# A change to a kernel

A Trainium2 kernel in raw Bass for eight cores. Each change is traced through the code before it is run; then its result is given, and at the end why.

## The inputs

From the reference program:

~~~python
kernel_name = 'mk_sandwich_d1_jaxref_4096_2f9baf'
~~~

The reference program's inputs, by name, type and shape, before any split over the cores:

~~~text
L0_attn_hidden_states: float32 [1, 8192, 4096]
L0_attn_up_w: float32 [1024, 4096]
L0_attn_gate_w: float32 [1024, 4096]
L0_attn_local_point: float32 [1024]
L0_attn_local_approx_output: float32 [4096, 1024]
L0_attn_fuse_weight: float32 [4096, 1024, 6]
L0_attn_discount_factor: float32 [6]
L0_attn_ffn_gate_w: float32 [9984, 4096]
L0_attn_ffn_up_w: float32 [9984, 4096]
L0_attn_ffn_down_w: float32 [4096, 9984]
L0_ffn_W_base: float32 [4096, 4096]
L0_ffn_b_base: float32 [4096]
L0_ffn_W_router: float32 [8, 4096]
L0_ffn_A: float32 [8, 16, 4096]
L0_ffn_B: float32 [8, 4096, 16]
~~~

## The kernel

This version passes the check below. Parts that the changes do not touch are left out, as marked.

~~~python
import numpy as np
import concourse.bass as bass
import concourse.mybir as mybir
from concourse.bass_utils import run_bass_kernel_spmd
F32 = mybir.dt.float32
BF16 = mybir.dt.bfloat16
AF = mybir.ActivationFunctionType
ALU = mybir.AluOpType
AX = mybir.AxisListType
T_CORE = 1024
NT = 512
HC = 32
SC = 8
D = 4096
# ... lines 15 to 17 left out
M3, M4, M1, M5, M2, M6, M7 = range(7)
BANK_OF = (BE, GA, AL, BE, GA, DE, AL)
ADDS = (False, False, False, True, True, False, True)
T1, T5, T2, T6, T7 = range(5)
# ... lines 22 to 25 left out
N_Q = 39
N_CAT = 24
N_PAIR = N_CAT + N_Q
N_PASS = 5
PASS_PAIRS = (13, 13, 13, 12, 12)
PASS_START = (0, 13, 26, 39, 51)
HP = 16
G_D = 2 * N_Q
N_G = G_D + N_PASS * HP
HB_N = 8
HB_ROWS = 6
KB = 1024
def build_core_program():
# ... lines 39 to 41 left out
    x_in = din("x_in", [T_CORE, D])
# ... lines 43 to 49 left out
    w_b_p = din("w_b_p", [HB_N * 4, 128, 8 * NT])
    bb_bc = din("bb_bc", [128, D])
    w_rT = din("w_rT", [D, 8])
    a_T = din("a_T", [D, 128])
    b_fl = din("b_fl", [128, D])
    ident_d = din("ident_c", [128, 128])
    esel_d = din("esel_c", [8, 128])
    out_hbm = nc.dram_tensor("out", [T_CORE, D], F32, kind="ExternalOutput").ap()
    def scratch(name, shape, dtype=F32):
        return nc.dram_tensor(name, shape, dtype, kind="Internal").ap()
# ... lines 60 to 66 stand in the diff
    def at(name, off, shape, dtype=F32):
        return nc.alloc_sbuf_tensor_at(name, shape, dtype, offset=base + int(off))
    ident = at("ident_sb", 0, [128, 128])
    identb = at("identb_sb", 512, [128, 128], BF16)
    esel_sb = at("esel_sb", 1792, [8, 128])
    lncol = at("lncol", 2336, [128, 32])
    nlp_sb = at("nlp_sb", 2592, [128, SC])
    rat_sb = at("rat_sb", 2624, [128, 6])
    df_sb = at("df_sb", 2656, [128, 6])
    lp_sb = at("lp_sb", 2688, [128, SC])
    X0 = 2.75 * KB
    XQ = {}
    for name, i in (("00", 0), ("11", 1), ("01", 2), ("10", 3)):
        XQ[name] = at("XQ" + name, X0 + 16 * KB * i, [128, 16 * NT], BF16)
    raw = [[at("raw%d%d" % (b, h), X0 + (32 + 16 * b + 8 * h) * KB, [128, 4096], BF16)
            for h in range(2)] for b in range(2)]
    R0 = X0 + 64 * KB
    XS = [at("XS%d" % i, R0 + 16 * KB * i, [128, 16 * NT], BF16) for i in range(5)]
    W0 = R0 + 80 * KB
    ws = [at("ws%d" % i, W0 + o * KB, [128, 2048], BF16) for i, o in enumerate((0, 4, 16, 20, 24))]
    raw_first = at("raw_first", W0 + 8 * KB, [128, 4096], BF16)
# ... lines 88 to 95 stand in the diff
    slots = [at("slot%d" % i, o, [128, 13 * NT], BF16) for i, o in enumerate(slot_at)]
    acc = [at("acc0", W0 + 8 * KB, [128, 4 * NT]), at("acc1", W0 + 36 * KB, [128, 4 * NT])]
    s0w = [at("s0w%d" % i, W0 + 8 * KB * i, [128, HC * 128], BF16) for i in range(3)]
    d_sb = at("d_sb", W0 + 24 * KB, [128, NT])
    dk_sb = at("dk_sb", W0 + 26 * KB, [128, NT])
    ta_sb = at("ta_sb", W0 + 28 * KB, [128, NT])
    tb_sb = at("tb_sb", W0 + 30 * KB, [128, NT])
    CB = [at("CB%d" % i, o, [128, 7 * NT], BF16)
          for i, o in enumerate((W0 + 32 * KB, W0 + 39 * KB, W0 + 46 * KB, R0 + 64 * KB))]
    t6_sb = at("t6_sb", W0 + 53 * KB, [128, 2 * NT], BF16)
    ws_first = at("ws_first", W0 + 55 * KB, [128, 2048], BF16)
    s0x = at("s0x", R0 + 72 * KB, [128, HC * 128], BF16)
    xraw = [at("xraw%d" % i, R0 + 16 * KB * i, [128, D]) for i in range(3)]
# ... lines 109 to 135 stand in the diff
        n = shape[1] * (2 if dtype == BF16 else 4)
        off8[0] += (n + 63) // 64 * 64
        return t
    lg_fm = base8("lg_fm", [8, T_CORE])
    h_sb = base8("h_sb", [128, T_CORE])
    wfm_sb = base8("wfm_sb", [8, T_CORE])
# ... lines 142 to 152 left out
    PB = [nc.alloc_psum_tensor("P%d" % i, [128, 512], F32) for i in range(8)]
    def sem(name):
        return nc.alloc_semaphore(name)
    const_in, bar = sem("const_in"), sem("bar")
    x1_in = [sem("x1_in%d" % i) for i in range(3)]
    s0w_in = [sem("s0w_in%d" % i) for i in range(3)]
    s0x_in = sem("s0x_in")
    raw_in = [[sem("raw_in%d%d" % (b, h)) for h in range(2)] for b in range(2)]
    rawf_in = sem("rawf_in")
    cat_out = [sem("cat_out%d" % i) for i in range(4)]
    t6_out = sem("t6_out")
    h_out = sem("h_out")
    slot_in = [sem("slot_in%d" % i) for i in range(9)]
    acc_in = [sem("acc_in0"), sem("acc_in1")]
# ... lines 167 to 174 stand in the diff
    wb_in = [[sem("wb_in%d%d" % (b, i)) for i in range(4)] for b in range(2)]
    bf_in = [sem("bf_in0"), sem("bf_in1")]
    bias_in = [sem("bias_in0"), sem("bias_in1")]
    f_out = [sem("f_out%d" % i) for i in range(8)]
    x9_in = [sem("x9_in0"), sem("x9_in1")]
    f9_in = [sem("f9_in0"), sem("f9_in1")]
    o9_out = [sem("o9_out0"), sem("o9_out1")]
    v0, v1, v0s, vxs = sem("v0"), sem("v1"), sem("v0s"), sem("vxs")
    vw, ve, vl, v6, v7, v8, v9 = (sem("vw"), sem("ve"), sem("vl"), sem("v6"), sem("v7"),
                                  sem("v8"), sem("v9"))
    a0, a1, a0s, ac, ag, al_, a6, a7, a9 = (
        sem("a0"), sem("a1"), sem("a0s"), sem("ac"), sem("ag"), sem("al"), sem("a6"), sem("a7"),
        sem("a9"))
    p1, p0s, pm, pl, plt, p6, p7, p8 = (sem("p1"), sem("p0s"), sem("pm"), sem("pl"), sem("plt"),
                                        sem("p6"), sem("p7"), sem("p8"))
# ... lines 190 to 193 left out
    def xl_block(tt, c0, nch):
        q = XQ[QUARTER[2 * (c0 // 16) + tt // 4]]
        t0 = (tt % 4) * 128
        return q[:, :].rearrange("p (c t) -> p c t", c=16)[:, c0 % 16:c0 % 16 + nch, t0:t0 + 128]
# ... lines 198 to 227 left out
    def cat_all(b):
        return 16 * CAT_BUF.count(b)
    def v0n(s, op, n):
        return v_len * s + V_AT[op, n]
    def pmn(g, i):
        return 7 * g + i + 1
    def vwn(g, j):
        return 5 * g + j + 1
# ... lines 236 to 249 left out
    def ven(g, op):
        return E_START[g] + E_OPS[kind(g)].index(op) + 1
    def agn(g, k):
        if g < G_D:
            return 4 * (g // 2) + k
        return 4 * N_Q + 2 * (g - G_D) + k
# ... lines 256 to 259 left out
    def slot_count(seq):
        return 16 * (seq // 9 + 1)
    def acc_loads(g):
# ... lines 263 to 270 stand in the diff
    def group(pe, out, pairs):
        inst = None
        for i, (l, r) in enumerate(pairs):
            inst = pe.matmul(out, l, r, start=(i == 0), stop=(i == len(pairs) - 1),
                             skip_group_check=True)
        return inst
    def pe_norm_in(pe, tt):
        pe.wait_ge(a1, a1s(tt, 2))
        for r in range(4):
# ... lines 280 to 284 left out
            inst = None
            pbb = PB[2 * r + 1][:, :].bitcast(BF16)
            for j in range(8):
                c = 8 * r + j
                inst = pe.transpose(pbb[:, j * 128:(j + 1) * 128],
# ... lines 290 to 308 left out
        for tt in range(4):
# ... lines 310 to 332 left out
    def pe_groups(pe):
        for g in range(N_G):
# ... lines 335 to 337 left out
            for i in range(7):
# ... lines 339 to 368 left out
                inst = None
                for k in range(m):
                    inst = pe.matmul(bank[BANK_OF[i]][:, :], wt[:, o + k * 128:o + (k + 1) * 128],
                                     x[:, k * NT:(k + 1) * NT], start=(k == 0 and not ADDS[i]),
                                     stop=(k == m - 1), skip_group_check=True)
                inst.then_inc(pm, 1)
    def raw_first_count(g):
        return raw_count(g) - (16 if g % 2 == 0 else 0)
    def bank_free(pe, g, b):
        k = kind(g)
        if b == BE:
            pe.wait_ge(ve, ven(g, "c00"))
# ... lines 381 to 384 left out
        else:
            pe.wait_ge(ve, ven(g, "c10" if k in ("up", "add") else "w2"))
            if k == "gate":
                pe.wait_ge(ag, agn(g, 2))
# ... lines 389 to 400 stand in the diff
                for i in range(2):
                    c = (2 * i + tt // 4) * NT + (tt % 4) * 128
                    inst = pe.transpose(PB[4 + r][:, (2 * j + i) * 128:(2 * j + i + 1) * 128],
# ... lines 404 to 448 stand in the diff
            group(pe, PB[n][0:8, :], [(wr8[:, hc * 8:(hc + 1) * 8], xl(hc, n))
                                      for hc in range(HC)]).then_inc(p7, 1)
            group(pe, PB[2 + n][:, :], [(asb8[:, hc * 128:(hc + 1) * 128], xl(hc, n))
                                        for hc in range(HC)]).then_inc(p7, 1)
        pe.wait_ge(v7, 3)
        inst = None
        for tt in range(8):
            inst = pe.transpose(PB[0][:, tt * 8:(tt + 1) * 8], lg_fm[0:8, tt * 128:(tt + 1) * 128],
                                ident[0:8, 0:8])
        inst.then_inc(p7, 1)
        pe.wait_ge(v7, 17)
        for tt in range(8):
            inst = pe.transpose(PB[tt // 4][0:8, (tt % 4) * 128:(tt % 4 + 1) * 128],
                                wtm_sb[:, tt * 8:(tt + 1) * 8], ident[:, :])
        inst.then_inc(p7, 1)
        pe.wait_ge(v7, 19)
        for n in range(2):
            pe.matmul(PB[2 + n][:, :], esel_sb[:, :], wfm_sb[0:8, n * NT:(n + 1) * NT],
                      start=True, stop=True, skip_group_check=True).then_inc(p7, 1)
    BLOCKS = [(c, tt) for c in range(HB_ROWS) for tt in range(8)]
    BLOCKS += [(c, tt) for tt in range(8) for c in range(HB_ROWS, HB_N)]
    BLOCK_AT = {b: j for j, b in enumerate(BLOCKS)}
# ... lines 471 to 477 stand in the diff
            b = c % 2
            if j >= 8:
                pe.wait_ge(v8, v8n(*BLOCKS[j - 8], 1))
            pb = PB[j % 8][:, :]
            t0 = (tt % 4) * 128
            for hc in range(HC):
                if tt == 0 and hc % 8 == 0:
                    pe.wait_ge(wb_in[b][hc // 8], 16 * (c // 2 + 1))
                pe.matmul(pb, xl(hc, tt // 4)[:, t0:t0 + 128], wbk[b][:, hc * NT:(hc + 1) * NT],
                          start=(hc == 0), stop=False, skip_group_check=True)
            if tt == 0:
                pe.wait_ge(bf_in[b], 16 * (c // 2 + 1))
            pe.matmul(pb, hw_sb[:, tt * 128:(tt + 1) * 128], bfl8[b][:, :], start=False, stop=True,
                      skip_group_check=True).then_inc(p8, 1)
# ... lines 492 to 518 left out
        for tt in range(8):
# ... lines 520 to 525 left out
    def sums(v, buf, done, n0):
        def part(i):
            return buf[:, i * NT:(i + 1) * NT]
        v.tensor_tensor(part(S6), part(B00), part(B01), ALU.add).then_inc(done, 1)
        v.tensor_tensor(part(S7), part(B10), part(B11), ALU.add).then_inc(done, 1)
        v.tensor_tensor(part(S1), part(B00), part(B11), ALU.add).then_inc(done, 1)
        v.wait_ge(done, n0 + 1)
        v.tensor_tensor(part(S3), part(B01), part(B11), ALU.subtract).then_inc(done, 1)
        v.wait_ge(done, n0 + 2)
        v.tensor_tensor(part(S4), part(B10), part(B00), ALU.subtract).then_inc(done, 1)
    def x_sums(v, i):
        x, y, op = (("01", "11", ALU.subtract), ("10", "00", ALU.subtract), ("00", "11", ALU.add),
                    ("00", "01", ALU.add), ("10", "11", ALU.add))[i]
        v.tensor_tensor(XS[i][:, :], XQ[x][:, :], XQ[y][:, :], op).then_inc(vxs, 1)
    def dve_up_gate(v):
        for s in range(SC):
            if 3 <= s < 7:
                x_sums(v, s - 3)
# ... lines 544 to 551 stand in the diff
                    v.scalar_tensor_tensor(dk_sb[:, :], tb_sb[:, :], THD, d_sb[:, :], ALU.is_le,
                                           ALU.mult).then_inc(v0s, 1)
                elif op == "t1":
                    v.wait_ge(p0s, p0n(s, n, 0))
                    v.wait_ge(a0s, a0n(s, n, A_T0))
                    v.scalar_tensor_tensor(ta_sb[:, :], up, rat_sb[:, 0:1], d_sb[:, :], ALU.mult,
                                           ALU.mult).then_inc(v0s, 1)
                elif op in ("t2", "t4"):
# ... lines 560 to 563 left out
                    v.scalar_tensor_tensor(tb_sb[:, :], ta_sb[:, :], rat_sb[:, m - 1:m],
                                           d_sb[:, :], ALU.mult, ALU.mult).then_inc(v0s, 1)
# ... lines 566 to 583 left out
    def weight_sum(v, g, j):
        m = 16 if g < G_D else PASS_PAIRS[(g - G_D) // HP]
        n = m * 128
        lo = raw_first if g == 0 else raw[g % 2][0]
        hi = raw[g % 2][1]
        a00, a11 = lo[:, 0:n], lo[:, n:2 * n]
        a01, a10 = hi[:, 0:n], hi[:, n:2 * n]
        x, y, op = ((a00, a11, ALU.add), (a00, a01, ALU.add), (a10, a11, ALU.add),
                    (a10, a00, ALU.subtract), (a01, a11, ALU.subtract))[j]
        if j == T1:
            if g == 0:
                v.wait_ge(rawf_in, 16)
            else:
                v.wait_ge(raw_in[g % 2][0], raw_first_count(g))
        if j == T5:
            v.wait_ge(raw_in[g % 2][1], raw_count(g))
        if g > 0:
            v.wait_ge(pm, pmn(g - 1, (M1, M5, M2, M6, M7)[j]))
        to = ws_first if g == 0 and j == T1 else ws[j]
        v.tensor_tensor(to[:, 0:n], x, y, op).then_inc(vw, 1)
# ... lines 604 to 610 stand in the diff
            if k in ("set", "add"):
                buf = acc[g % 2]
                out = {i: buf[:, i * NT:(i + 1) * NT] for i in range(4)}
            gq = {i: G[:, i * NT:(i + 1) * NT] for i in range(4)}
            nxt = g + 1 < N_G
            v.wait_ge(ac, g + 1)
            v.wait_ge(pm, pmn(g, M4))
            v.tensor_tensor(u_sb[:, :], c3_sb[:, :], ga, ALU.add).then_inc(ve, 1)
            v.wait_ge(pm, pmn(g, M1))
# ... lines 620 to 627 stand in the diff
                v.wait_ge(acc_in[g % 2], acc_loads(g))
                v.wait_ge(ve, ven(g, "w"))
                v.tensor_tensor(w_sb[:, :], w_sb[:, :], out[3], ALU.add).then_inc(ve, 1)
            if nxt:
                weight_sum(v, g + 1, T5)
            if k == "up":
                v.wait_ge(pm, pmn(g, M5))
# ... lines 635 to 637 left out
                else:
                    v.wait_ge(cat_out[1], cat_all(1))
                v.tensor_tensor(HB[:, B01 * NT:(B01 + 1) * NT], gq[1], be, ALU.mult).then_inc(ve, 1)
            if k == "add":
                v.wait_ge(pm, pmn(g, M5))
                v.tensor_tensor(out[1], be, out[1], ALU.add).then_inc(ve, 1)
            if nxt:
                weight_sum(v, g + 1, T2)
            v.wait_ge(pm, pmn(g, M2))
            v.wait_ge(ve, ven(g, "w3" if k == "add" else "w"))
# ... lines 648 to 657 left out
            v.wait_ge(pm, pmn(g, M6))
            v.wait_ge(ve, ven(g, "w2"))
            if k == "gate":
                if g > 0:
                    v.wait_ge(ve, ven(g - 1, "h11"))
                v.tensor_tensor(gq[3], w_sb[:, :], de, ALU.add).then_inc(ve, 1)
            elif k == "up":
                v.tensor_tensor(w_sb[:, :], w_sb[:, :], de, ALU.add).then_inc(ve, 1)
                v.wait_ge(ve, ven(g, "c11"))
                v.wait_ge(ag, agn(g, 3))
                v.tensor_tensor(HB[:, B11 * NT:(B11 + 1) * NT], gq[3], w_sb[:, :],
                                ALU.mult).then_inc(ve, 1)
            else:
                if k == "set" and g >= G_D + 2:
                    v.wait_ge(acc_out[g % 2], acc_stores(g - 2))
                elif g == G_D:
                    v.wait_ge(ve, ven(G_D - 1, "S4"))
                elif k == "set":
                    v.wait_ge(h_out, 16 * N_Q)
                v.tensor_tensor(out[3], w_sb[:, :], de, ALU.add).then_inc(ve, 1)
# ... lines 678 to 683 stand in the diff
                v.tensor_tensor(s_sb[:, :], s_sb[:, :], out[0], ALU.add).then_inc(ve, 1)
                v.wait_ge(ve, ven(g, "s3"))
            if k == "gate":
                v.tensor_tensor(gq[0], s_sb[:, :], be, ALU.subtract).then_inc(ve, 1)
            elif k == "up":
                v.tensor_tensor(s_sb[:, :], s_sb[:, :], be, ALU.subtract).then_inc(ve, 1)
                v.wait_ge(ve, ven(g, "c00"))
                v.wait_ge(ag, agn(g, 4))
                v.tensor_tensor(HB[:, B00 * NT:(B00 + 1) * NT], gq[0], s_sb[:, :],
                                ALU.mult).then_inc(ve, 1)
                v.wait_ge(ve, ven(g, "h00"))
                sums(v, HB, ve, ven(g, "h00"))
# ... lines 696 to 760 stand in the diff
        def per_token(t):
            return t[:, :].unsqueeze(2).broadcast_to([128, 8, 8])
        for n in range(2):
            v.wait_ge(p7, 2 * n + 1)
            v.tensor_copy(lg_fm[:, n * NT:(n + 1) * NT], PB[n][0:8, :]).then_inc(v7, 1)
            v.wait_ge(p7, 2 * n + 2)
            v.tensor_copy(h_sb[:, n * NT:(n + 1) * NT], PB[2 + n][:, :]).then_inc(v7, 1)
        v.wait_ge(p7, 5)
        v.tensor_copy(lg_tm[:, :], PB[0][:, 0:64]).then_inc(v7, 1)
# ... lines 770 to 774 left out
        v.scalar_tensor_tensor(msk_sb[:, :], d1_sb[:, :], -1e30, lg_tm[:, :], ALU.mult,
                               ALU.add).then_inc(v7, 1)
# ... lines 777 to 800 left out
    def dve_base(v):
        def block(c, tt):
# ... lines 803 to 816 left out
            v.tensor_tensor(to, PB[j % 8][:, :], bias8[c % 2][:, :], ALU.add).then_inc(v8, 1)
            v.wait_ge(v8, v8n(c, tt, 1))
            o = (8 * tt + c) * 6
            v.bn_stats(bns8[:, o:o + 6], to).then_inc(v8, 1)
        def statistics(tt):
            m = mv8[:, 8 * tt:8 * tt + 8]
            v.wait_ge(v8, v8n(HB_N - 1, tt, 2))
            v.bn_aggr(m[:, 0:2], bns8[:, 48 * tt:48 * tt + 48]).then_inc(v9, 1)
            v.wait_ge(v9, v9s(tt, 1))
            v.tensor_scalar(m[:, 2:3], m[:, 1:2], EPS, None, ALU.add).then_inc(v9, 1)
            v.wait_ge(v9, v9s(tt, 2))
            v.reciprocal(m[:, 3:4], m[:, 2:3]).then_inc(v9, 1)
# ... lines 829 to 834 stand in the diff
            v.wait_ge(a9, 2 * tt + 2)
            v.tensor_tensor(fin[b][:, :], fin[b][:, :], y9[b][:, :], ALU.add).then_inc(v9, 1)
        for c, tt in BLOCKS:
# ... lines 838 to 840 left out
            if c == HB_N - 1:
                statistics(tt)
        total(7)
    def vector_program(v):
        v.wait_ge(const_in, CONSTS * 16)
        v.tensor_scalar(nlp_sb[:, :], lp_sb[:, :], -1.0, None, ALU.mult).then_inc(v0, 1)
        v.tensor_copy(identb[:, :], ident[:, :]).then_inc(v0, 1)
        v.tensor_scalar(rat_sb[:, 0:1], df_sb[:, 0:1], -1.0, None, ALU.mult).then_inc(v0, 1)
# ... lines 849 to 857 left out
    def act_norm_in(s_):
        s_.wait_ge(v0, 4)
        s_.activation(rat_sb[:, :], rat_sb[:, :], AF.Exp).then_inc(a0, 1)
        def normed(tt):
            b = tt % 2
            s_.wait_ge(v1, v1s(tt, 11))
            s_.activation(mv1[b][:, 4:5], mv1[b][:, 3:4], AF.Sqrt).then_inc(a1, 1)
            s_.wait_ge(v1, v1s(tt, 12))
            if tt >= 2:
                s_.wait_ge(p1, 4 * (tt - 1))
            s_.activation(xb1[b][:, :], xraw[tt % 3][:, :], AF.Identity, bias=mv1[b][:, 5:6],
                          scale=mv1[b][:, 4:5]).then_inc(a1, 1)
        normed(0)
        for tt in range(8):
# ... lines 872 to 877 left out
    def act_up_gate(s_):
        for s in range(SC):
            for n in range(2):
# ... lines 881 to 885 left out
                s_.activation(d_sb[:, :], gate, AF.Identity,
                              bias=nlp_sb[:, s:s + 1]).then_inc(a0s, 1)
                if s + n > 0:
                    s_.wait_ge(a0s, a0n(s, n, 0))
                s_.activation(tb_sb[:, :], gate, AF.Abs,
                              bias=nlp_sb[:, s:s + 1]).then_inc(a0s, 1)
# ... lines 892 to 903 left out
    def act_groups(s_):
        s_.wait_ge(v0s, v0n(SC - 1, "t6", 1))
        s_.wait_ge(a0s, a0n(SC, 0, 0))
        for g in range(N_G):
# ... lines 908 to 940 left out
            if last:
                q = p + 1 if g >= G_D else 0
                if q < N_PASS:
                    for i in range(7):
# ... lines 945 to 949 left out
                        if q == 0:
                            s_.wait_ge(pm, pmn(g, (0, M3, M4, M1, M5, M2, M6)[i]))
                        else:
                            s_.wait_ge(pm, pmn(g, i - 2))
                        load_block(s_, q, i)
            if g >= G_D and hp == 4 and p + 1 < N_PASS:
                load_block(s_, p + 1, 0)
                load_block(s_, p + 1, 1)
    def load_block(e, q, i):
        m, q0 = PASS_PAIRS[q], PASS_START[q]
        seq = slot_seq(q, i)
# ... lines 961 to 1002 stand in the diff
    def act_out(s_):
        for tt in range(8):
            b = tt % 2
# ... lines 1006 to 1014 stand in the diff
        act_up_gate(s_)
        act_groups(s_)
# ... lines 1017 to 1021 left out
    def sync_program(sp):
# ... lines 1023 to 1026 left out
        for tt in range(8):
            if tt >= 3:
                sp.wait_ge(a1, a1s(tt - 3, 2))
            sp.dma_start(xraw[tt % 3][:, :],
                         x_in[tt * 128:(tt + 1) * 128, :]).then_inc(x1_in[tt % 3], 16)
        for s in range(SC):
            for j in range(3):
                sp.wait_ge(v0s, v0n(s, "c%d" % j, 1))
                k = (3 * s + j) * NT
                sp.dma_start(hx[:, :, k:k + NT].rearrange("i p t -> p i t"),
                             CB[CAT_BUF[3 * s + j]][:, :].rearrange("p (i t) -> p i t", i=7)).then_inc(
                                 cat_out[CAT_BUF[3 * s + j]], 16)
            sp.dma_start(lx[:, s * T_CORE:(s + 1) * T_CORE], t6_sb[:, :]).then_inc(t6_out, 16)
        for b in range(4):
            sp.wait_ge(cat_out[b], cat_all(b))
        sp.wait_ge(t6_out, 16 * SC)
        for q in range(N_Q):
            sp.wait_ge(ve, ven(2 * q + 1, "S4"))
            k = (N_CAT + q) * NT
            sp.dma_start(hx[:, :, k:k + NT].rearrange("i p t -> p i t"),
                         HB[:, :].rearrange("p (i t) -> p i t", i=7)).then_inc(h_out, 16)
# ... lines 1048 to 1091 stand in the diff
        def rows_in(tt):
            sp.dma_start(fin[tt % 2][:, 0:HB_ROWS * NT],
# ... lines 1094 to 1099 stand in the diff
            for tt in range(8):
                sp.wait_ge(v8, v8n(c, tt, 1))
                sp.dma_start(sc_f[tt][:, c * NT:(c + 1) * NT],
                             fin[1][:, tt * NT:(tt + 1) * NT]).then_inc(f_out[tt], 16)
            bias(c + 2)
# ... lines 1105 to 1108 left out
        rows_in(0)
        for tt in range(1, 8):
            sp.wait_ge(f_out[tt], 16 * HB_ROWS)
# ... lines 1112 to 1118 stand in the diff
                first_rows_in(tt + 2)
                sp.wait_ge(o9_out[tt % 2], 16 * (tt // 2 + 1))
                rows_in(tt + 2)
        sp.wait_ge(o9_out[0], 64)
        sp.wait_ge(o9_out[1], 64)
    def store_acc(sp, g):
        sp.wait_ge(ve, ven(g, "c00"))
# ... lines 1126 to 1136 stand in the diff
            if seq == 3:
                gp.dma_start(s0x[:, :], w_gate_p[1]).then_inc(s0x_in, 16)
                continue
            if seq > 3:
                prev = 0 if seq == 6 else seq - 3
                gp.wait_ge(p0s, p0n(prev // 2, 1, prev % 2))
            gp.dma_start(s0w[s0_buf(seq)][:, :],
                         (w_up_p, w_gate_p)[seq % 2][seq // 2]).then_inc(s0w_in[s0_buf(seq)], 16)
# ... lines 1145 to 1152 stand in the diff
            for h in range(2):
                if g < G_D:
                    n, src = 4096, w_ff_p[g][:, h * 4096:(h + 1) * 4096]
                else:
                    p, hp = (g - G_D) // HP, (g - G_D) % HP
# ... lines 1158 to 1160 left out
                if g > 0 or h > 0:
                    gp.dma_start(raw[g % 2][h][:, 0:n], src).then_inc(raw_in[g % 2][h], 16)
        for hp in range(HP):
# ... lines 1164 to 1190 stand in the diff
        block.tensor(tensor_program)
        block.vector(vector_program)
        block.scalar(scalar_program)
# ... lines 1194 to 1270 left out
~~~

## The check

Each version is built for the chip and then run in the instruction-level simulator with its race detector on. The run must end, and the outputs must be finite and agree with the reference within bounds. A version can fail by a data race, a semaphore race, a deadlock, NaN or inf, wrong values, a read of memory that it has not written, or a refusal by the build. The simulator fills memory that was never written with NaN and refuses most reads of bytes that still belong to an earlier tile. The race detector takes semaphore waits and drains, with what follows from them, as order. Queue order serves between TensorE's matmuls and transposes, except in the row-tile case below; on another engine it does not order a compute instruction's write after an earlier compute instruction's read, whatever the distance. It also counts as data races, when nothing orders them, two engines on one PSUM bank and 32-partition quadrant, reads included; two matmuls from different row tiles of one tiling mode into one bank and quadrant; and two Pool instructions in which different Q7 cores both read or both write the same 16 partitions, the cores being counted from each operand's start partition. A wait on an engine's compute instruction covers its earlier compute instructions. Most reads of SBUF or PSUM bytes last written under another tensor's name are refused, padding included.

## Change 1, to the kernel above

~~~diff
--- before.py
+++ after.py
@@ -60,7 +60,6 @@
     hx = scratch("hx", [7, 128, N_PAIR * NT], BF16)
     lx = scratch("lx", [128, SC * T_CORE], BF16)
     sc_p = scratch("sc_p", [HP, 128, 4 * NT])
-    sc_a = scratch("sc_a", [8, 128, D])
     sc_x2 = scratch("sc_x2", [8, 128, D])
     sc_f = scratch("sc_f", [8, 128, D])
     base = (nc.sbuf_base + 63) // 64 * 64
@@ -88,8 +87,8 @@
     G = at("G_sb", W0 + 8 * KB, [128, 4 * NT])
     c3_sb = at("c3_sb", W0 + 28 * KB, [128, NT])
     u_sb = at("u_sb", W0 + 30 * KB, [128, NT])
-    w_sb = at("w_sb", W0 + 32 * KB, [128, NT])
-    s_sb = at("s_sb", W0 + 34 * KB, [128, NT])
+    w_sb = at("w_sb", W0 + 59 * KB, [128, NT])
+    s_sb = at("s_sb", W0 + 32 * KB, [128, NT])
     HB = at("HB", W0 + 36 * KB, [128, 7 * NT], BF16)
     slot_at = (W0 + 45 * KB, R0, R0 + 13 * KB, R0 + 26 * KB, X0 + 16 * KB, X0, R0 + 39 * KB,
                R0 + 52 * KB, R0 + 65 * KB)
@@ -109,27 +108,28 @@
     xb1 = [at("xb1%d" % i, R0 + (48 + 8 * i) * KB, [128, D], BF16) for i in range(2)]
     bns1 = [at("bns1%d" % i, R0 + (64 + i) * KB, [128, 48]) for i in range(2)]
     mv1 = [at("mv1%d" % i, R0 + (66 + i) * KB, [128, 8]) for i in range(2)]
-    lxs = [at("lxs0", slot_at[8], [128, 4 * T_CORE], BF16),
-           at("lxs1", slot_at[0], [128, 4 * T_CORE], BF16)]
-    wl = [at("wl%d" % b, X0 + (32 + 16 * b) * KB, [128, 2 * SC * 128], BF16) for b in range(2)]
-    rtm = [at("rtm%d" % b, X0 + (36 + 16 * b) * KB, [128, 2048]) for b in range(2)]
-    bns = at("bns", W0, [128, 8 * HP * 6])
-    mv = at("mv", W0 + 4 * KB, [128, 16])
-    a_tm = [at("a_tm%d" % b, R0 + (64 + 16 * b) * KB, [128, D]) for b in range(2)]
-    xm = [at("xm%d" % b, R0 + (96 + 16 * b) * KB, [128, D]) for b in range(2)]
-    xlnb = [at("xlnb%d" % b, R0 + (48 + 8 * b) * KB, [128, D], BF16) for b in range(2)]
-    bns6 = [at("bns6%d" % b, W0 + (58 + b) * KB, [128, 48]) for b in range(2)]
-    mv6 = at("mv6", W0 + 60 * KB, [128, 16])
-    asb8 = at("asb8", R0 + 32 * KB, [128, HC * 128], BF16)
-    wr8 = at("wr8", R0 + 40 * KB, [128, HC * 8], BF16)
+    lxs = [at("lxs0", X0 + 56 * KB, [128, 4 * T_CORE], BF16),
+           at("lxs1", X0 + 8 * KB, [128, 4 * T_CORE], BF16)]
+    wl = [at("wl%d" % b, X0 + (32 + 4 * b) * KB, [128, 2 * SC * 128], BF16) for b in range(2)]
+    lacc = [at("lacc0", X0 + 40 * KB, [128, 4 * NT]), at("lacc1", X0, [128, 4 * NT])]
+    a_all = at("a_all", R0, [128, 8 * D])
+    bns = at("bns", W0 + 59.5 * KB, [128, 8 * 8 * 6])
+    mv = at("mv", W0 + 58.25 * KB, [128, 16])
+    xm_at = [X0 + 16 * KB, X0 + 32 * KB] + [R0 + 16 * i * KB for i in range(6)]
+    xm = [at("xm%d" % i, o, [128, D]) for i, o in enumerate(xm_at)]
+    xlnb = [at("xlnb%d" % i, o, [128, D], BF16) for i, o in enumerate(xm_at)]
+    bns6 = [at("bns6%d" % b, W0 + (58.5 + 0.25 * b) * KB, [128, 48]) for b in range(2)]
+    mv6 = at("mv6", W0 + 58.375 * KB, [128, 16])
+    asb8 = at("asb8", W0 + 48 * KB, [128, HC * 128], BF16)
+    wr8 = at("wr8", W0 + 56 * KB, [128, HC * 8], BF16)
     wbk = [at("wbk%d" % b, R0 + 32 * b * KB, [128, HC * NT], BF16) for b in range(2)]
     fin = [at("fin%d" % b, R0 + (64 + 16 * b) * KB, [128, D]) for b in range(2)]
     y9 = [at("y9%d" % b, R0 + (96 + 16 * b) * KB, [128, D]) for b in range(2)]
     bias8 = [at("bias8%d" % b, W0 + (48 + 2 * b) * KB, [128, NT]) for b in range(2)]
     bfl8 = [at("bfl8%d" % b, W0 + (52 + b) * KB, [128, NT], BF16) for b in range(2)]
     hw_sb = at("hw_sb", W0 + 54 * KB, [128, T_CORE], BF16)
-    bns8 = at("bns8", W0 + 56 * KB, [128, 8 * HB_N * 6])
-    mv8 = at("mv8", W0 + 60 * KB + 512, [128, 8 * 8])
+    bns8 = at("bns8", W0 + 56.5 * KB, [128, 8 * HB_N * 6])
+    mv8 = at("mv8", W0 + 58 * KB, [128, 8 * 8])
     off8 = [R0 + 64 * KB]
     def base8(name, shape, dtype=F32):
         t = at(name, off8[0], shape, dtype)
@@ -167,8 +167,6 @@
     acc_out = [sem("acc_out0"), sem("acc_out1")]
     lx_in = [sem("lx_in0"), sem("lx_in1")]
     wl_in = [sem("wl_in0"), sem("wl_in1")]
-    a_out = [sem("a_out0"), sem("a_out1")]
-    a6_in = [sem("a6_in0"), sem("a6_in1")]
     x6_in = [sem("x6_in0"), sem("x6_in1")]
     x2_out = [sem("x2_out0"), sem("x2_out1")]
     lora_in = sem("lora_in")
@@ -263,8 +261,24 @@
         return 16 * ((g - (G_D + HP)) // 2 + 1)
     def acc_stores(g):
         return 16 * ((g - G_D) // 2 + 1)
-    def v6n(tt, k):
-        return 17 * tt + k
+    VL_AT = {}
+    for hp_ in range(HP):
+        for c_ in range(4):
+            VL_AT["add", hp_, c_] = len(VL_AT) + 1
+        if hp_ % 2 and hp_ >= 3:
+            for t_ in range(8):
+                VL_AT["bn", (hp_ - 3) // 2, t_] = len(VL_AT) + 1
+    for t_ in range(8):
+        VL_AT["bn", HP // 2 - 1, t_] = len(VL_AT) + 1
+    VL_END = len(VL_AT)
+    def v6s(tt, k):
+        return 13 * tt + max(tt - 1, 0) + k
+    def v6e(tt):
+        return 13 * min(tt + 2, 8) + tt + 1
+    def a6s(tt, k):
+        return 2 * tt + 3 * max(tt - 1, 0) + k
+    def a6e(tt, k):
+        return 2 * min(tt + 2, 8) + 3 * tt + k
     def bar_wait(e, nth):
         e.nop().then_inc(bar, 1)
         e.wait_ge(bar, 4 * nth)
@@ -389,12 +403,13 @@
             if k == "set":
                 pe.wait_ge(ag, agn(g, 2))
     def pe_turn(pe, hp):
-        pe.wait_ge(vl, 12 * hp + 4)
-        if hp > 0:
-            pe.wait_ge(vl, 12 * (hp - 1) + 12)
-            pe.wait_ge(al_, 4 * hp)
-        buf = acc[(N_G + hp) % 2]
+        pe.wait_ge(vl, VL_AT["add", hp, 3])
+        if hp == 0:
+            pe.wait_ge(ve, ven(N_G - 1, "c00"))
+        buf = lacc[hp % 2]
         for r in range(4):
+            if hp > 0:
+                pe.wait_ge(al_, 4 * (hp - 1) + r + 1)
             inst = None
             for j in range(2):
                 tt = 2 * r + j
@@ -404,45 +419,41 @@
                                         buf[:, c:c + 128], ident[:, :])
             inst.then_inc(plt, 1)
     def pe_last_pass(pe):
-        pe.wait_ge(lx_in[0], 16)
-        pe.wait_ge(lx_in[1], 16)
-        pe.wait_ge(ve, ven(N_G - 1, "c00"))
+        pe.wait_ge(ve, ven(N_G - 2, "c00"))
         for hp in range(HP):
             pe.wait_ge(wl_in[hp % 2], 16 * (hp // 2 + 1))
             for c in range(4):
                 i, n = c // 2, c % 2
                 if hp > 0:
-                    pe.wait_ge(vl, 12 * (hp - 1) + c + 1)
-                group(pe, PB[c][:, :],
-                      [(wl[hp % 2][:, (8 * i + s) * 128:(8 * i + s + 1) * 128],
-                        lxs[s // 4][:, (s % 4) * T_CORE + n * NT:(s % 4) * T_CORE + (n + 1) * NT])
-                       for s in range(SC)]).then_inc(pl, 1)
+                    pe.wait_ge(vl, VL_AT["add", hp - 1, c])
+                for s in range(SC):
+                    if hp == 0 and c == 0 and s % 4 == 0:
+                        pe.wait_ge(lx_in[s // 4], 16)
+                    o = (s % 4) * T_CORE + n * NT
+                    inst = pe.matmul(PB[c][:, :], wl[hp % 2][:, (8 * i + s) * 128:(8 * i + s + 1) * 128],
+                                     lxs[s // 4][:, o:o + NT], start=(s == 0), stop=(s == SC - 1),
+                                     skip_group_check=True)
+                inst.then_inc(pl, 1)
             if hp > 0:
                 pe_turn(pe, hp - 1)
         pe_turn(pe, HP - 1)
-        pe.wait_ge(plt, 4 * HP)
-        bar_wait(pe, 1)
     def pe_mid(pe):
         for tt in range(8):
-            pe.wait_ge(a6, a6n(tt, 3))
+            pe.wait_ge(a6, a6s(tt, 2))
             for r in range(4):
                 if tt > 0:
-                    mid_bank_free(pe, tt - 1, r)
+                    if r < 3:
+                        pe.wait_ge(a6, a6e(tt - 1, r + 1))
+                    else:
+                        pe.wait_ge(v6, v6e(tt - 1))
                 inst = None
                 pbb = PB[r][:, :].bitcast(BF16)
                 for j in range(8):
                     c = 8 * r + j
                     inst = pe.transpose(pbb[:, j * 128:(j + 1) * 128],
-                                        xlnb[tt % 2][:, c * 128:(c + 1) * 128], identb[:, :])
+                                        xlnb[tt][:, c * 128:(c + 1) * 128], identb[:, :])
                 inst.then_inc(p6, 1)
-        bar_wait(pe, 2)
-    def mid_bank_free(e, tt, r):
-        if r < 2:
-            e.wait_ge(a6, a6n(tt, 4 + r))
-        else:
-            e.wait_ge(v6, v6n(tt, 16 + r - 2))
-    def a6n(tt, k):
-        return 5 * tt + k
+        bar_wait(pe, 1)
     def pe_router(pe):
         pe.wait_ge(lora_in, 32)
         for n in range(2):
@@ -471,7 +482,7 @@
     def v8n(c, tt, k):
         return 2 * BLOCK_AT[c, tt] + k
     def v9s(tt, k):
-        return 5 * tt + k
+        return 6 * tt + k
     def pe_base(pe):
         pe.wait_ge(v7, 21)
         for j, (c, tt) in enumerate(BLOCKS):
@@ -544,8 +555,6 @@
             for op, n in V_OPS:
                 if s == SC - 1 and op == "dk" and n == 1:
                     weight_sum(v, 0, T1)
-                    v.wait_ge(cat_out[3], cat_all(3))
-                    x_sums(v, 4)
                 up = PB[4 * (s % 2) + n][:, :]
                 if op == "dk":
                     v.wait_ge(a0s, a0n(s, n, A_ABS))
@@ -604,7 +613,6 @@
     def dve_groups(v):
         v.wait_ge(p0s, 4 * SC)
         v.wait_ge(v0s, v_len * SC)
-        v.wait_ge(cat_out[0], cat_all(0))
         for g in range(N_G):
             k = kind(g)
             al, be, ga, de = [PB[4 * (g % 2) + b][:, :] for b in range(4)]
@@ -620,8 +628,12 @@
             v.wait_ge(ve, ven(g, "u"))
             v.tensor_tensor(w_sb[:, :], al, u_sb[:, :], ALU.add).then_inc(ve, 1)
             if g == 0:
-                for j in (T5, T2, T6, T7):
-                    weight_sum(v, 0, j)
+                weight_sum(v, 0, T5)
+                weight_sum(v, 0, T2)
+                v.wait_ge(cat_out[3], cat_all(3))
+                x_sums(v, 4)
+                weight_sum(v, 0, T6)
+                weight_sum(v, 0, T7)
             if nxt:
                 weight_sum(v, g + 1, T1)
             if k == "add":
@@ -678,6 +690,8 @@
             if nxt:
                 weight_sum(v, g + 1, T7)
             v.wait_ge(pm, pmn(g, M7))
+            if g == 0:
+                v.wait_ge(cat_out[0], cat_all(0))
             v.tensor_tensor(s_sb[:, :], al, u_sb[:, :], ALU.add).then_inc(ve, 1)
             v.wait_ge(ve, ven(g, "s"))
             if k == "add":
@@ -696,65 +710,67 @@
             else:
                 v.tensor_tensor(out[0], s_sb[:, :], be, ALU.subtract).then_inc(ve, 1)
     def dve_last_pass(v):
+        def rows_statistics(k, n0):
+            v.wait_ge(al_, 4 * (2 * k + 1) + 4)
+            for tt in range(8):
+                o = (tt * 8 + k) * 6
+                c = tt * D + k * 512
+                v.bn_stats(bns[:, o:o + 6], a_all[:, c:c + 512]).then_inc(vl, 1)
         for hp in range(HP):
-            buf = acc[(N_G + hp) % 2]
-            v.wait_ge(acc_in[(N_G + hp) % 2], acc_loads(N_G + hp))
+            buf = lacc[hp % 2]
+            v.wait_ge(acc_in[hp % 2], acc_loads(N_G + hp))
             for c in range(4):
                 v.wait_ge(pl, 4 * hp + c + 1)
                 v.tensor_tensor(buf[:, c * NT:(c + 1) * NT], PB[c][:, :],
                                 buf[:, c * NT:(c + 1) * NT], ALU.add).then_inc(vl, 1)
-            for tt in range(8):
-                r, j = tt // 2, tt % 2
-                v.wait_ge(al_, 4 * hp + r + 1)
-                o = (tt * HP + hp) * 6
-                v.bn_stats(bns[:, o:o + 6], rtm[hp % 2][:, tt * 256:(tt + 1) * 256]).then_inc(vl, 1)
-        v.wait_ge(vl, 12 * HP)
+            if hp % 2 and hp >= 3:
+                rows_statistics((hp - 3) // 2, hp)
+        rows_statistics(HP // 2 - 1, HP)
+        v.wait_ge(vl, VL_END)
         for tt in range(8):
-            v.bn_aggr(mv[:, 2 * tt:2 * tt + 2],
-                      bns[:, tt * HP * 6:(tt + 1) * HP * 6]).then_inc(vl, 1)
-        v.wait_ge(vl, 12 * HP + 8)
+            v.bn_aggr(mv[:, 2 * tt:2 * tt + 2], bns[:, tt * 48:(tt + 1) * 48]).then_inc(vl, 1)
+        v.wait_ge(vl, VL_END + 8)
         mvr = mv[:, :].rearrange("p (t two) -> p t two", two=2)
         v.tensor_scalar(lncol[:, 8:16], mvr[:, :, 1:2].rearrange("p t o -> p (t o)"), EPS, None,
                         ALU.add).then_inc(vl, 1)
-        v.wait_ge(vl, 12 * HP + 9)
+        v.wait_ge(vl, VL_END + 9)
         v.reciprocal(lncol[:, 0:8], lncol[:, 8:16]).then_inc(vl, 1)
         v.wait_ge(al_, 4 * HP + 1)
         v.scalar_tensor_tensor(lncol[:, 8:16], mvr[:, :, 0:1].rearrange("p t o -> p (t o)"), -1.0,
                                lncol[:, 0:8], ALU.mult, ALU.mult).then_inc(vl, 1)
-        v.wait_ge(vl, 12 * HP + 11)
-        bar_wait(v, 1)
     def dve_mid(v):
-        def evac(tt):
-            for r in range(2, 4):
-                v.wait_ge(p6, 4 * tt + r + 1)
-                v.tensor_copy(xl_block(tt, 8 * r, 8), PB[r][:, :].bitcast(BF16).rearrange(
-                    "p (c t) -> p c t", c=8)).then_inc(v6, 1)
-        for tt in range(8):
+        def row_sum(tt):
             b = tt % 2
+            rows = a_all[:, tt * D:(tt + 1) * D]
             v.wait_ge(x6_in[b], 16 * (tt // 2 + 1))
-            v.wait_ge(a6, a6n(tt, 1))
-            v.tensor_tensor(xm[b][:, :], a_tm[b][:, :], xm[b][:, :], ALU.add).then_inc(v6, 1)
-            v.wait_ge(v6, v6n(tt, 1))
+            v.scalar_tensor_tensor(rows, rows, lncol[:, tt:tt + 1], xm[tt][:, :], ALU.mult,
+                                   ALU.add).then_inc(v6, 1)
+            v.wait_ge(v6, v6s(tt, 1))
             for c in range(8):
                 v.bn_stats(bns6[b][:, 6 * c:6 * c + 6],
-                           xm[b][:, c * 512:(c + 1) * 512]).then_inc(v6, 1)
-            v.wait_ge(v6, v6n(tt, 9))
+                           a_all[:, tt * D + c * 512:tt * D + (c + 1) * 512]).then_inc(v6, 1)
+            v.wait_ge(v6, v6s(tt, 9))
+            if tt >= 2:
+                v.wait_ge(a6, a6s(tt - 2, 2))
             v.bn_aggr(mv6[:, 2 * b:2 * b + 2], bns6[b][:, :]).then_inc(v6, 1)
-            v.wait_ge(v6, v6n(tt, 10))
+            v.wait_ge(v6, v6s(tt, 10))
             v.tensor_scalar(mv6[:, 4 + b:5 + b], mv6[:, 2 * b + 1:2 * b + 2], EPS, None,
                             ALU.add).then_inc(v6, 1)
-            v.wait_ge(v6, v6n(tt, 11))
+            v.wait_ge(v6, v6s(tt, 11))
             v.reciprocal(mv6[:, 6 + b:7 + b], mv6[:, 4 + b:5 + b]).then_inc(v6, 1)
-            v.wait_ge(a6, a6n(tt, 2))
-            v.wait_ge(v6, v6n(tt, 12))
+            v.wait_ge(a6, a6s(tt, 1))
             v.scalar_tensor_tensor(mv6[:, 10 + b:11 + b], mv6[:, 2 * b:2 * b + 1], -1.0,
                                    mv6[:, 8 + b:9 + b], ALU.mult, ALU.mult).then_inc(v6, 1)
-            v.wait_ge(v6, v6n(tt, 13))
-            v.tensor_copy(mv6[:, 12:13], mv6[:, 10 + b:11 + b]).then_inc(v6, 1)
-            v.tensor_copy(mv6[:, 13:14], mv6[:, 10 + b:11 + b]).then_inc(v6, 1)
-            evac(tt)
-        v.wait_ge(v6, v6n(7, 17))
-        bar_wait(v, 2)
+        v.wait_ge(vl, VL_END + 11)
+        row_sum(0)
+        for tt in range(8):
+            if tt < 7:
+                row_sum(tt + 1)
+            v.wait_ge(p6, 4 * tt + 4)
+            v.tensor_copy(xl_block(tt, 24, 8), PB[3][:, :].bitcast(BF16).rearrange(
+                "p (c t) -> p c t", c=8)).then_inc(v6, 1)
+        v.wait_ge(v6, v6e(7))
+        bar_wait(v, 1)
     def dve_router(v):
         def lg3(t):
             return t[:, :].rearrange("p (t e) -> p t e", e=8)
@@ -829,6 +845,8 @@
             v.wait_ge(a9, 2 * tt + 1)
             v.scalar_tensor_tensor(m[:, 5:6], m[:, 0:1], -1.0, m[:, 4:5], ALU.mult,
                                    ALU.mult).then_inc(v9, 1)
+            v.wait_ge(v9, v9s(tt, 4))
+            v.tensor_tensor(m[:, 6:7], m[:, 5:6], lncol[:, 8 + tt:9 + tt], ALU.add).then_inc(v9, 1)
         def total(tt):
             b = tt % 2
             v.wait_ge(x9_in[b], 16 * (tt // 2 + 1))
@@ -961,42 +979,35 @@
         e.dma_start(slots[seq % 9][:, 0:m * NT],
                     hx[BLOCK_OF[i]][:, q0 * NT:(q0 + m) * NT]).then_inc(slot_in[seq % 9], 16)
     def act_last_pass(s_):
+        rows = a_all[:, :].rearrange("p (t d) -> p t d", t=8)
+        s_.wait_ge(acc_out[0], acc_stores(N_G - 2))
+        s_.wait_ge(acc_out[1], acc_stores(N_G - 1))
         for hp in range(HP):
             for r in range(4):
                 s_.wait_ge(plt, 4 * hp + r + 1)
-                if hp >= 2:
-                    s_.wait_ge(a_out[hp % 2], 16 * (hp // 2))
-                    s_.wait_ge(vl, 12 * (hp - 2) + 4 + 2 * r + 2)
-                s_.activation(rtm[hp % 2][:, r * NT:(r + 1) * NT], PB[4 + r][:, :],
+                s_.activation(rows[:, 2 * r:2 * r + 2, hp * 256:(hp + 1) * 256],
+                              PB[4 + r][:, :].rearrange("p (t d) -> p t d", t=2),
                               AF.Copy).then_inc(al_, 1)
-        s_.wait_ge(vl, 12 * HP + 10)
+        s_.wait_ge(vl, VL_END + 10)
         s_.activation(lncol[:, 0:8], lncol[:, 0:8], AF.Sqrt).then_inc(al_, 1)
-        s_.wait_ge(al_, 4 * HP + 1)
-        bar_wait(s_, 1)
     def act_mid(s_):
-        def scaled(tt):
+        def normed(tt):
             b = tt % 2
-            s_.wait_ge(a6_in[b], 16 * (tt // 2 + 1))
-            s_.activation(a_tm[b][:, :], a_tm[b][:, :], AF.Identity, bias=lncol[:, 8 + tt:9 + tt],
-                          scale=lncol[:, tt:tt + 1]).then_inc(a6, 1)
-        scaled(0)
+            s_.wait_ge(v6, v6s(tt, 12))
+            s_.activation(mv6[:, 8 + b:9 + b], mv6[:, 6 + b:7 + b], AF.Sqrt).then_inc(a6, 1)
+            s_.wait_ge(v6, v6s(tt, 13))
+            s_.activation(xlnb[tt][:, :], a_all[:, tt * D:(tt + 1) * D], AF.Identity,
+                          bias=mv6[:, 10 + b:11 + b], scale=mv6[:, 8 + b:9 + b]).then_inc(a6, 1)
+        normed(0)
         for tt in range(8):
-            b = tt % 2
-            s_.wait_ge(v6, v6n(tt, 12))
-            s_.activation(mv6[:, 8 + b:9 + b], mv6[:, 6 + b:7 + b], AF.Sqrt).then_inc(a6, 1)
-            s_.wait_ge(v6, v6n(tt, 13))
-            if tt >= 2:
-                s_.wait_ge(p6, 4 * (tt - 1))
-            s_.activation(xlnb[b][:, :], xm[b][:, :], AF.Identity, bias=mv6[:, 10 + b:11 + b],
-                          scale=mv6[:, 8 + b:9 + b]).then_inc(a6, 1)
-            for r in range(2):
+            if tt < 7:
+                normed(tt + 1)
+            for r in range(3):
                 s_.wait_ge(p6, 4 * tt + r + 1)
                 s_.activation(xl_block(tt, 8 * r, 8), PB[r][:, :].bitcast(BF16).rearrange(
                     "p (c t) -> p c t", c=8), AF.Copy).then_inc(a6, 1)
-            if tt < 7:
-                scaled(tt + 1)
-        s_.wait_ge(a6, a6n(7, 5))
-        bar_wait(s_, 2)
+        s_.wait_ge(a6, a6e(7, 3))
+        bar_wait(s_, 1)
     def act_base(s_):
         s_.wait_ge(v7, 10)
         s_.activation(e2_sb[:, :], den_sb[:, :], AF.Exp).then_inc(a7, 1)
@@ -1006,9 +1017,9 @@
             m = mv8[:, 8 * tt:8 * tt + 8]
             s_.wait_ge(v9, v9s(tt, 3))
             s_.activation(m[:, 4:5], m[:, 3:4], AF.Sqrt).then_inc(a9, 1)
-            s_.wait_ge(v9, v9s(tt, 4))
+            s_.wait_ge(v9, v9s(tt, 5))
             s_.wait_ge(f9_in[b], 16 * (tt // 2 + 1))
-            s_.activation(fin[b][:, :], fin[b][:, :], AF.Identity, bias=m[:, 5:6],
+            s_.activation(fin[b][:, :], fin[b][:, :], AF.Identity, bias=m[:, 6:7],
                           scale=m[:, 4:5]).then_inc(a9, 1)
     def scalar_program(s_):
         act_norm_in(s_)
@@ -1048,44 +1059,37 @@
             if q == 0:
                 load_block(sp, 0, 0)
         sp.wait_ge(h_out, 16 * N_Q)
-        for g in range(G_D, N_G + HP):
+        for g in range(G_D, N_G):
             b = g % 2
-            hp = (g - G_D) % HP
             if g >= G_D + HP:
-                sp.wait_ge(acc_out[b], acc_stores(g - 2) if g - 2 < N_G else acc_stores(N_G - 2 + b))
-                if g - 2 >= N_G:
-                    sp.wait_ge(plt, 4 * (g - 2 - N_G) + 4)
-                sp.dma_start(acc[b][:, :], sc_p[hp]).then_inc(acc_in[b], 16)
-            if g - 1 >= G_D and g - 1 < N_G:
+                sp.wait_ge(acc_out[b], acc_stores(g - 2))
+                sp.dma_start(acc[b][:, :], sc_p[(g - G_D) % HP]).then_inc(acc_in[b], 16)
+            if g - 1 >= G_D:
                 store_acc(sp, g - 1)
-            if g - 1 >= N_G:
-                store_rows(sp, g - 1 - N_G)
-            if g == N_G - 1:
-                for c in range(2):
-                    sp.dma_start(lxs[c][:, :], lx[:, 4 * c * T_CORE:4 * (c + 1) * T_CORE]).then_inc(
-                        lx_in[c], 16)
-        store_rows(sp, HP - 1)
-        sp.wait_ge(a_out[0], 16 * HP // 2)
-        sp.wait_ge(a_out[1], 16 * HP // 2)
-        bar_wait(sp, 1)
+        sp.wait_ge(vw, vwn(N_G - 1, T7))
+        last_blocks_in(sp, 0)
+        sums_in(sp, 0)
+        sp.wait_ge(pm, pmn(N_G - 1, M2))
+        last_blocks_in(sp, 1)
+        sums_in(sp, 1)
+        store_acc(sp, N_G - 1)
+        for hp in range(2, HP):
+            sp.wait_ge(plt, 4 * (hp - 2) + 4)
+            sums_in(sp, hp)
+            if hp == 8:
+                activations_in(sp, 0)
+        sp.wait_ge(pl, 4 * HP)
+        sp.wait_ge(plt, 4 * (HP - 2) + 4)
+        activations_in(sp, 1)
         for tt in range(8):
-            b = tt % 2
-            if tt >= 2:
-                sp.wait_ge(v6, v6n(tt - 2, 1))
-            sp.dma_start(a_tm[b][:, :], sc_a[tt]).then_inc(a6_in[b], 16)
-            if tt >= 2:
-                sp.wait_ge(x2_out[b], 16 * (tt // 2))
-                sp.wait_ge(a6, a6n(tt - 2, 3))
-                sp.wait_ge(v6, v6n(tt - 2, 9))
-            sp.dma_start(xm[b][:, :], x_in[tt * 128:(tt + 1) * 128, :]).then_inc(x6_in[b], 16)
-            if tt >= 1:
-                sp.wait_ge(v6, v6n(tt - 1, 1))
-                sp.dma_start(sc_x2[tt - 1], xm[1 - b][:, :]).then_inc(x2_out[1 - b], 16)
-        sp.wait_ge(v6, v6n(7, 1))
-        sp.dma_start(sc_x2[7], xm[1][:, :]).then_inc(x2_out[1], 16)
+            sp.wait_ge(v6, v6s(tt, 1))
+            sp.dma_start(sc_x2[tt], a_all[:, tt * D:(tt + 1) * D]).then_inc(x2_out[tt % 2], 16)
+            if tt + 2 < 8:
+                sp.wait_ge(x2_out[tt % 2], 16 * (tt // 2 + 1))
+                activations_in(sp, tt + 2)
         sp.wait_ge(x2_out[0], 64)
         sp.wait_ge(x2_out[1], 64)
-        bar_wait(sp, 2)
+        bar_wait(sp, 1)
         def bias(c):
             sp.dma_start(bias8[c % 2][:, :], bb_bc[:, c * NT:(c + 1) * NT]).then_inc(
                 bias_in[c % 2], 16)
@@ -1094,6 +1098,7 @@
                          sc_f[tt][:, 0:HB_ROWS * NT]).then_inc(f9_in[tt % 2], 16)
         def first_rows_in(tt):
             sp.dma_start(y9[tt % 2][:, :], sc_x2[tt]).then_inc(x9_in[tt % 2], 16)
+        sp.wait_ge(p7, 4)
         bias(0)
         bias(1)
         for c in range(HB_ROWS):
@@ -1112,7 +1117,7 @@
         sp.wait_ge(v8, v8n(HB_ROWS - 1, 7, 2))
         rows_in(1)
         for tt in range(8):
-            sp.wait_ge(v9, v9s(tt, 5))
+            sp.wait_ge(v9, v9s(tt, 6))
             sp.dma_start(out_hbm[tt * 128:(tt + 1) * 128, :], fin[tt % 2][:, :]).then_inc(
                 o9_out[tt % 2], 16)
             if tt + 2 < 8:
@@ -1126,11 +1131,13 @@
         if kind(g) == "set":
             sp.wait_ge(ag, agn(g, 2))
         sp.dma_start(sc_p[(g - G_D) % HP], acc[g % 2][:, :]).then_inc(acc_out[g % 2], 16)
-    def store_rows(sp, hp):
-        sp.wait_ge(al_, 4 * hp + 4)
-        sp.dma_start(sc_a[:, :, hp * 256:(hp + 1) * 256].rearrange("c p t -> p c t"),
-                     rtm[hp % 2][:, :].rearrange("p (c t) -> p c t", c=8)).then_inc(
-                         a_out[hp % 2], 16)
+    def last_blocks_in(sp, c):
+        sp.dma_start(lxs[c][:, :], lx[:, 4 * c * T_CORE:4 * (c + 1) * T_CORE]).then_inc(lx_in[c], 16)
+    def sums_in(sp, hp):
+        sp.wait_ge(acc_out[hp % 2], acc_stores(N_G - HP + hp))
+        sp.dma_start(lacc[hp % 2][:, :], sc_p[hp]).then_inc(acc_in[hp % 2], 16)
+    def activations_in(sp, tt):
+        sp.dma_start(xm[tt][:, :], x_in[tt * 128:(tt + 1) * 128, :]).then_inc(x6_in[tt % 2], 16)
     def gpsimd_program(gp):
         gp.wait_ge(x1_in[1], 16)
         for seq in range(2 * SC):
@@ -1145,8 +1152,9 @@
         gp.wait_ge(p0s, 4 * (SC - 2) + 4)
         gp.dma_start(raw_first[:, :], w_ff_p[0][:, 0:4096]).then_inc(rawf_in, 16)
         gp.wait_ge(p0s, 4 * SC)
-        gp.wait_ge(vxs, 5)
         for g in range(N_G):
+            if g < 2:
+                gp.wait_ge(vxs, 4 + g)
             if g >= 2:
                 gp.wait_ge(vw, vwn(g - 2, T7))
                 gp.wait_ge(pm, pmn(g - 2, M4))
@@ -1164,27 +1172,28 @@
             if hp >= 2:
                 gp.wait_ge(pl, 4 * (hp - 2) + 4)
             else:
-                gp.wait_ge(vw, vwn(N_G - 1, T7))
-                gp.wait_ge(pm, pmn(N_G - 2 + hp, M4))
+                gp.wait_ge(vw, vwn(N_G - 2, T7))
+                gp.wait_ge(pm, pmn(N_G - 2, M4))
             gp.dma_start(wl[hp % 2][:, :], w_l_p[hp]).then_inc(wl_in[hp % 2], 16)
-        gp.wait_ge(bar, 4)
-        gp.dma_start(asb8[:, :].rearrange("p (c f) -> p c f", c=HC),
-                     a_T.rearrange("(c p) f -> p c f", p=128)).then_inc(lora_in, 16)
-        gp.dma_start(wr8[:, :].rearrange("p (c f) -> p c f", c=HC),
-                     w_rT.rearrange("(c p) f -> p c f", p=128)).then_inc(lora_in, 16)
+            if hp == 5:
+                gp.dma_start(asb8[:, :].rearrange("p (c f) -> p c f", c=HC),
+                             a_T.rearrange("(c p) f -> p c f", p=128)).then_inc(lora_in, 16)
+                gp.dma_start(wr8[:, :].rearrange("p (c f) -> p c f", c=HC),
+                             w_rT.rearrange("(c p) f -> p c f", p=128)).then_inc(lora_in, 16)
         for c in range(HB_N):
             b = c % 2
             if c == 0:
-                gp.wait_ge(x6_in[0], 64)
-                gp.wait_ge(x6_in[1], 64)
+                gp.wait_ge(p6, 16)
             elif c == 1:
-                gp.wait_ge(p7, 4)
+                gp.wait_ge(p6, 24)
             else:
                 gp.wait_ge(p8, BLOCK_AT[c - 2, 7] + 1)
-            gp.dma_start(bfl8[b][:, :], b_fl[:, c * NT:(c + 1) * NT]).then_inc(bf_in[b], 16)
             for i in range(4):
                 gp.dma_start(wbk[b][:, 8 * i * NT:8 * (i + 1) * NT],
                              w_b_p[4 * c + i]).then_inc(wb_in[b][i], 16)
+            if c < 2:
+                gp.wait_ge(p7, 4)
+            gp.dma_start(bfl8[b][:, :], b_fl[:, c * NT:(c + 1) * NT]).then_inc(bf_in[b], 16)
         gp.wait_ge(o9_out[0], 64)
         gp.wait_ge(o9_out[1], 64)
     with nc.Block() as block:
~~~

### Trace

1. Hunks in order, no judgement.
- `sc_a` is dropped. `w_sb` moves to W0+59K and `s_sb` to W0+32K.
- New layout for `lxs`, `wl`, `lacc`, `a_all` (R0, 128 KiB), `bns`, `mv`, `xm`, `xlnb`, `bns6`, `mv6`, `asb8`, `wr8`, `bns8`, `mv8`.
- `a_out` and `a6_in` go. `v6n`/`a6n` become `v6s`, `v6e`, `a6s`, `a6e`; `VL_AT` is added for the counts on `vl`.
- `pe_turn`, `pe_last_pass` and `pe_mid` get new waits. `v9s` goes from 5 to 6 per row.
- `x_sums(v, 4)` and the `cat_out[3]`, `cat_out[0]` waits move into group 0.
- `dve_last_pass`, `dve_mid`, `act_last_pass` and `act_mid` now work in `a_all`; the statistics get an added op on `m[:, 6:7]`.
- Sync: new last-pass loads, sc_x2 stores and `activations_in`. Pool: earlier `wl`, `asb8`, `wr8`, `wbk` loads, later `bfl8`.

2. Space. W0 = 2.75+64+80 = 146.75 KiB. `w_sb` and `bns` both end at W0+61K = 207.75 KiB over `base`; the old top was `mv8`, at W0+60.75K. The growth is 256 bytes and `nc.sbuf_base` is not printed, so no total can be formed.

3. `w_sb`, `s_sb`. `ws_first` spans W0+55..59K and `slot0` W0+45..58K, so W0+59..61K is free during the groups. `s_sb` lies in CB0 (W0+32..39K). Is CB0 still being stored when it is first written? `if g == 0: v.wait_ge(cat_out[0], cat_all(0))` stands directly before the printed write of `s_sb`. HB is written only in later groups. Among the printed writes, nothing is open.

4. `x_sums(v, 4)` writes XS4 at R0+64..80K, over CB3 and `s0x`. The `cat_out[3]` wait covers CB3, and `v.wait_ge(p0s, 4 * SC)` covers `s0x`. Could Pool overwrite its sources? It reads XQ10 and XQ11. Group 0's raw[0][1] goes to X0+40..48K (XQ01) after `vxs` 4; group 1's raw[1] goes over XQ10 after `vxs` 5. DVE's T5 needs raw[0][1], which needs only vxs 4, so there is no cycle. The PE waits for XS4 are left out.

5. Last-pass inputs. G_D = 78, N_G = 158. `wl` (X0+32..40K) lies on raw[0][0], last used by g=156; `vwn(156,T7)` and `pmn(156,M4)` cover it. `lxs0` (X0+56..64K) and `lacc0` (X0+40..48K) lie on raw[1][1] and raw[0][1], covered by `vwn(157,T7)`. `lacc1` and `lxs1` lie on slot5 (X0..13K), behind `pmn(157,M2)`; the function giving the slot's user is not printed.

6. Counts on `acc_in`: g=94..157 gives 32 loads per parity, and `acc_loads(158)` = 16*33, which fits. Can `sums_in(sp, 1)` increment acc_in[1] before DVE's wait of g=157 for the 32nd load? Its waits are `acc_out[1] >= acc_stores(143)` and pm(157,M2). The DMA page of the Trainium skill says that two DMAs in flight on one semaphore can fill each other's count. On acc_in[0], DVE reaches T7 of 157 only after its acc_in[0] wait of g=156. For acc_in[1], M2 of 157 would have to follow DVE's wait; PE's waits in `pe_groups` are left out. This remains possible, not shown.

7. `a_all` covers R0 to W0+48K: slots, `ws`, `acc`, G, `s_sb`. ACT's first write waits plt 1. PE's turn 0 waits `ve, ven(N_G - 1, "c00")`, and PE has then issued all groups. The two `acc_out` waits cover the stores from `acc`. The write `rows[:, 2r:2r+2, hp*256:...]` is 2x256 from a 512-column bank, a legal ScalarE read of PSUM. `bn_stats` of k=0 waits al_ 8, so turns 0 and 1 are done and 512 columns are filled.

8. Cycle check. At hp=3 DVE needs al_ 8, from turn 1, which PE issues in its hp=2 trip after `VL_AT["add",1,3]`. That add is already done. The final k=7 needs al_ 64, from turn 15, which follows add 15. This runs through.

9. Middle counts. `row_sum` makes 1+8+1+1+1+1 = 13 increments. The order is row_sum 0, row_sum 1, evac 0, row_sum 2; `v6s(2,k)` = 26+1+k fits, and `v6e(0)` = 27 fits. ACT runs normed 0, normed 1, three copies; `a6s(2,k)` = 4+3+k fits. The barrier now counts PE, DVE, ACT and SP once, which is 4.

10. `xm`. `xm_at = [X0+16K, X0+32K] + [R0 + 16*i*KB ...]`, so xm[2] is R0..R0+16K. `a_all` row 0 is D*4 = 16 KiB at R0: the same bytes. Who still reads row 0 when xm[2] is loaded?
- SP, tt=0: `sp.wait_ge(v6, v6s(tt, 1))` = v6>=1, store row 0 to sc_x2[0], `sp.wait_ge(x2_out[0], 16)`, then `activations_in(sp, 2)` writes xm[2].
- DVE, tt=0: v6=1 is the sum alone. The eight `bn_stats` reading `a_all[:, 0:4096]` raise v6 to 2..9 afterwards.
- ACT: `normed(0)` reads `a_all[:, 0:D]` after v6>=13 and raises a6 to 2.

11. Does any wait on SP bring in v6>=9 or a6>=2 before that load? The store needs only v6>=1, and x2_out only says that the store has finished reading. The last waits before the loop are pl 64 and plt 60, all earlier. The removed code had `sp.wait_ge(a6, a6n(tt - 2, 3))` and `sp.wait_ge(v6, v6n(tt - 2, 9))` before its reload; neither has a successor. So the DMA write to R0..R0+16K is unordered with eight DVE reads and one ACT read.

12. Middle and last trip. tt=3 loads xm[5] at R0+48K, over row 3, on v6>=v6s(3,1) = 42 alone. tt=5 loads xm[7] at R0+80K, over row 5. The same holds for all six loads. xm[0] and xm[1] are clear: X0+16..32K is idle by hp=8, and X0+32..48K waits pl 64 and plt 60.

13. The rest. `asb8`/`wr8` at hp=5 overwrite slot0 after pl 16, when the groups are over. `wbk0` (R0..32K) waits p6 16, so xlnb[2] and xlnb[3] have been transposed. `bfl8` and `bias8` lie on `asb8` and wait p7 4, after both groups that read it. `m[:, 6:7]` is written at `v9s(tt,5)`, which ACT awaits.

14. Weighing. Steps 10 to 12 give an ordering fault present on every schedule: SP reloads the row slot while its sum is still to be read for statistics and normalisation. The counter overlap of step 6 lies earlier but hangs on unseen PE waits, so it ranks second. Wrong values could follow from the same overwrite, but the detector should report the race first. The forecast is a data race on `a_all` against `xm`.

Verdict before the run: it fails with a data race (chance of passing: 4 in 100).

### Result

The version failed with a semaphore race.

~~~text
SemaphoreRace: SP (I-32593) increments semaphore 130:acc_in1 from 512 to 528 and is not ordered after DVE (I-29592)'s wait for it >= 512, which can be met by SP (I-32583) (incremented it to 512) and also by this update: on hardware the wait may pass after either.
~~~

## Trying a fix

Step 6 left this open: DVE's wait for `acc_in1` >= 512 is group 157's, I-32583 its load, and I-32593 `sums_in(sp, 1)`. A wait for the counted loads in `sums_in` orders the increments. Steps 10 to 12 found another missing wait, on `a6`; it is mended too.

~~~diff
--- before.py
+++ after.py
@@ -1087,4 +1087,5 @@
             if tt + 2 < 8:
                 sp.wait_ge(x2_out[tt % 2], 16 * (tt // 2 + 1))
+                sp.wait_ge(a6, a6s(tt, 2))
                 activations_in(sp, tt + 2)
         sp.wait_ge(x2_out[0], 64)
@@ -1136,4 +1137,5 @@
     def sums_in(sp, hp):
         sp.wait_ge(acc_out[hp % 2], acc_stores(N_G - HP + hp))
+        sp.wait_ge(acc_in[hp % 2], acc_loads(N_G + hp) - 16)
         sp.dma_start(lacc[hp % 2][:, :], sc_p[hp]).then_inc(acc_in[hp % 2], 16)
     def activations_in(sp, tt):
~~~

For hp = 1 the new wait asks for 33*16 - 16 = 512, so the 528 follows every counted increment. `a6s(tt, 2)` follows `normed(tt)`, which follows the row's eight `bn_stats`, so the reload of the row comes last. Neither wait closes a cycle: `normed(tt)` needs only inputs loaded in earlier trips. No space changes. What remains is a fault at a left-out line, such as a slot's last reader, that the first stop hid. Chance of passing: 85 in 100.

The patched version passed the check.

The patched version passed, so no reported race is left; it was not run on a chip. The `acc_in` wait cures the counter race: SP gives up issuing `sums_in(sp, 1)` while group 157's load is in flight. At the other calls that wait is already implied. The `a6` wait gives up reloading a row before its normalisation. The `a6` wait comes later in SP's program than `sums_in(sp, 1)`, so only the `acc_in` wait can have ordered the reported increment. No run reported the row fault, so the runs do not show that the `a6` wait is needed; that rests on the code.

## Why change 1 failed

The deciding rule, from the detector's treatment of a wait for at least a count: an increment that the wait did not count, but that could help meet it, must be ordered after the wait, or after the increments that the wait counted. `vwn(N_G - 1, T7)`, signalled in group 156, `pmn(N_G - 1, M2)` and the wait on `acc_out[1]` supplied neither. Before the change, load 159 waited for `acc_stores(g - 2)`, the store of 157, which follows `c00` of 157 and so DVE's wait.

The second fault, read from the code and reported by no run, has its own rule: a DMA may overwrite bytes only after their last readers, and a store's completion does not by itself cover the other readers: here it covers the store's own read, not the row's eight `bn_stats` or its normalisation. The removed waits on `a6` and `v6` had covered the other readers.

A chip could be harmed (not run): the Trainium skill's DMA page states that two DMAs in flight on one semaphore can fill each other's count, so DVE could add a stale `acc[1]`.

The trace in hindsight. Step 6 reached the exact pair and parity, then left it as "possible, not shown", and step 14 ranked it below the data race. It supposed that a PE wait might order M2 of 157 behind DVE's wait. The printed lines pointed the other way: M2 adds into GA, whose printed DVE read, `u`, comes before the `acc_in` wait, and the T2 weight sum for 157 is made in group 156. Step 6 never asked what had protected load 159 before.

The fault of steps 10 to 12 is real in the code, though no run reported it. It lies later in the program than the reported race, as step 14 itself noted; what was wrong there was to rank it above the counter overlap and forecast a data race.

To carry over. When a prefetch moves earlier but keeps its loop's semaphore, check that each new increment is ordered after the last older wait it could help meet, or after the increments which that wait counts, and look at what the removed wait supplied.
